# A change to a kernel

A Trainium2 kernel in Tile for eight cores. Each change is traced through the code before it is run; then its result is given, and at the end why.

## The inputs

From the reference program:

~~~python
kernel_name = 'mk_macaron_d1_jaxref_r8_138754'
~~~

The reference program's inputs, by name, type and shape, before any split over the cores:

~~~text
L0_attn_x: bfloat16 [2, 1024, 128]
L0_attn_Wq: bfloat16 [128, 128]
L0_attn_bq: bfloat16 [128]
L0_attn_Wk: bfloat16 [128, 1024]
L0_attn_bk: bfloat16 [1024]
L0_attn_Wv: bfloat16 [128, 1024]
L0_attn_bv: bfloat16 [1024]
L0_attn_Wo: bfloat16 [1024, 128]
L0_attn_bo: bfloat16 [128]
L0_attn_Wc: bfloat16 [8, 64]
L0_ffn_group_centroids: bfloat16 [8, 128]
L0_ffn_expert_centroids: bfloat16 [32, 128]
L0_ffn_bias: bfloat16 [32]
L0_ffn_wg: bfloat16 [32, 128, 256]
L0_ffn_wu: bfloat16 [32, 128, 256]
L0_ffn_wd: bfloat16 [32, 256, 128]
L0_ffn_sg: bfloat16 [128, 256]
L0_ffn_su: bfloat16 [128, 256]
L0_ffn_sd: bfloat16 [256, 128]
~~~

## The kernel

This version passes the check below.

~~~python
import contextlib
import numpy as np
import concourse.bass as bass
from concourse import mybir
F32 = mybir.dt.float32
BF = mybir.dt.bfloat16
AF = mybir.ActivationFunctionType
OP = mybir.AluOpType
AX = mybir.AxisListType
R8 = ("core_a", "core_b", "hbm")
GROUPS = [list(range(8))]
E, G, H, D = 32, 8, 256, 128
CAP = 320
def input_shard_spec():
    return {
        "L0_attn_x": (None, R8, None),
        "L0_attn_Wq": (None, R8),
        "L0_attn_bq": (R8,),
        "L0_attn_Wk": (None, R8),
        "L0_attn_Wv": (None, R8),
    }
def kernel(tc, ins, outs):
    nc = tc.nc
    st = contextlib.ExitStack()
    with st:
        st.enter_context(tc.manual_schedule(engines={mybir.EngineType.PE, mybir.EngineType.DVE}))
        clock = [0.0]
        chains = []
        def spawn(gen, delay=0.0):
            chains.append([clock[0] + delay, gen])
        nested = [False]
        def tick(dt):
            clock[0] += dt
            if nested[0]:
                return
            nested[0] = True
            due = [c for c in chains if c[0] <= clock[0]]
            for c in due:
                with tc.high_priority():
                    lat = next(c[1], None)
                if lat is None:
                    chains.remove(c)
                else:
                    c[0] = clock[0] + lat
            nested[0] = False
        def drain(gen):
            if nested[0]:
                for _ in gen:
                    pass
                chains[:] = [c for c in chains if c[1] is not gen]
            while any(c[1] is gen for c in chains):
                tick(0.25)
        cst = st.enter_context(tc.sbuf_pool(name="cst", bufs=1))
        sb = st.enter_context(tc.sbuf_pool(name="sb", bufs=1))
        ps = st.enter_context(tc.psum_pool(name="ps", bufs=1))
        dram = st.enter_context(tc.tile_pool(name="dram", bufs=3, space=bass.MemoryType.DRAM))
        def psA(name, shape=(128, 512), dt=F32):
            return ps.tile(list(shape), dt, name=name, tag="A", bufs=6)
        def psX(name, shape, dt=F32):
            return ps.tile(list(shape), dt, name=name, tag="X", bufs=2)
        def after(dmas, mm):
            for d in dmas:
                tc.add_manual_dep(d.ins, mm.ins.name, mybir.DependencyInfo(
                    mybir.DependencyClass.Sync, mybir.DependencyReason.DATA), reason="pace the weight loads")
        x_bf = cst.tile([128, 2, D], BF, name="x_bf")
        cent_bf = cst.tile([G + E, D], BF, name="cent_bf")
        sgu = cst.tile([128, 2, H], BF, name="sgu")
        bias_bf = cst.tile([128, E], BF, name="bias_bf")
        nc.sync.dma_start(out=x_bf[:], in_=ins["L0_attn_x"].rearrange("b p d -> p b d"))
        nc.scalar.dma_start(out=cent_bf[0:G, :], in_=ins["L0_ffn_group_centroids"][:, :])
        nc.sync.dma_start(out=cent_bf[G:, :], in_=ins["L0_ffn_expert_centroids"][:, :])
        nc.scalar.dma_start(out=bias_bf[:], in_=ins["L0_ffn_bias"][:].unsqueeze(0).broadcast_to([128, E]))
        nc.sync.dma_start(out=sgu[:, 0, :], in_=ins["L0_ffn_sg"][:, :])
        nc.sync.dma_start(out=sgu[:, 1, :], in_=ins["L0_ffn_su"][:, :])
        wg = cst.tile([128, E, H], BF, name="wg")
        wu = cst.tile([128, E, H], BF, name="wu")
        wd = cst.tile([128, E, 2, D], BF, name="wd")
        sd = cst.tile([128, 2, D], BF, name="sd")
        warm = cst.tile([128, 512], BF, name="warm")
        nc.vector.memset(warm[:], 0.0)
        dum = cst.tile([128, 1], F32, name="dum")
        nc.vector.memset(dum[:], 0.0)
        nc.scalar.activation(out=dum[:], in_=dum[:], func=AF.Silu)
        pwm = psA("pwm")
        def warmup(n):
            for _ in range(n):
                nc.tensor.matmul(pwm[:], lhsT=warm[:, 0:128], rhs=warm[:], start=True, stop=True)
        def wload(c0, c1):
            a = nc.sync.dma_start(out=wg[:, c0:c1, :], in_=ins["L0_ffn_wg"][c0:c1].rearrange("e d h -> d e h"))
            b = nc.sync.dma_start(out=wu[:, c0:c1, :], in_=ins["L0_ffn_wu"][c0:c1].rearrange("e d h -> d e h"))
            return [a, b]
        def wdload(c0, c1):
            return [nc.sync.dma_start(
                out=wd[:, c0:c1, :, :], in_=ins["L0_ffn_wd"][c0:c1].rearrange("e (p j) d -> p e j d", j=2))]
        wload(0, 2)
        wload(2, 4)
        wload(4, 8)
        nc.sync.dma_start(out=sd[:], in_=ins["L0_ffn_sd"].rearrange("(p j) d -> p j d", j=2))
        wload(8, 12)
        wload(12, 16)
        wload(16, 20)
        tab = np.zeros((8, 8, 128), np.float32)
        for r in range(8):
            tab[r, :r, :] = 1.0
        tabd = nc.inline_tensor(tab)
        rmask = cst.tile([8, 128], F32, name="rmask")
        pid = nc.sync.partition_id()
        nc.sync.dma_start(out=rmask[:], in_=tabd[bass.ds(pid, 1), :, :].rearrange("o k m -> (o k) m"))
        idb = cst.tile([128, 128], BF, name="idb")
        idf = cst.tile([128, 128], F32, name="idf")
        for t in (idb, idf):
            nc.gpsimd.memset(t[:], 0.0)
            nc.gpsimd.affine_select(out=t[:], in_=t[:], compare_op=OP.not_equal, fill=1.0, base=0,
                                    pattern=[[-1, 128]], channel_multiplier=1)
        cpow = cst.tile([128, 2], F32, name="cpow")
        nc.vector.memset(cpow[:], -0.5)
        ones_bf = cst.tile([128, 128], BF, name="ones_bf")
        nc.vector.memset(ones_bf[:], 1.0)
        ones8 = cst.tile([8, 128], F32, name="ones8")
        nc.vector.memset(ones8[:], 1.0)
        tri = cst.tile([128, 128], BF, name="tri")
        x0 = sb.tile([128, 2, D], F32, name="x0")
        def ln_stats(xt, bs, nm):
            n = len(bs)
            s6 = sb.tile([128, n, 6], F32, name="s6" + nm)
            mv = sb.tile([128, n, 2], F32, name="mv" + nm)
            rstd = sb.tile([128, n], F32, name="rstd" + nm)
            ve = sb.tile([128, n], F32, name="ve" + nm)
            for k, b in enumerate(bs):
                nc.vector.bn_stats(out=s6[:, k, :], in_=xt[:, b, :])
            for k, b in enumerate(bs):
                nc.vector.bn_aggr(out=mv[:, k, :], in_=s6[:, k, :])
            nc.vector.tensor_scalar(out=ve[:], in0=mv[:, :, 1], scalar1=1e-5, scalar2=None, op0=OP.add)
            nc.gpsimd.tensor_tensor(out=rstd[:], in0=ve[:], in1=cpow[:, 0:n], op=OP.pow)
            return mv, rstd
        ch = cst.tile([128, G + E], BF, name="ch")
        cl = cst.tile([128, G + E], BF, name="cl")
        def centroids():
            n = G + E
            c6 = sb.tile([n, 6], F32, name="c6")
            cmv = sb.tile([n, 2], F32, name="cmv")
            cn = sb.tile([n, D], F32, name="cn")
            css = sb.tile([n, 1], F32, name="css")
            crn = sb.tile([n, 1], F32, name="crn")
            nc.vector.bn_stats(out=c6[:], in_=cent_bf[:])
            nc.vector.bn_aggr(out=cmv[:], in_=c6[:])
            nc.vector.scalar_tensor_tensor(out=css[:], in0=cmv[:, 0:1], scalar=cmv[:, 0:1], in1=cmv[:, 1:2], op0=OP.mult, op1=OP.add)
            nc.vector.tensor_scalar(out=css[:], in0=css[:], scalar1=float(D), scalar2=1e-24, op0=OP.mult, op1=OP.max)
            nc.gpsimd.tensor_tensor(out=crn[:], in0=css[:], in1=cpow[0:n, 0:1], op=OP.pow)
            yield
            nc.vector.tensor_scalar(out=cn[:], in0=cent_bf[:], scalar1=cmv[:, 0:1], scalar2=crn[:], op0=OP.subtract, op1=OP.mult)
            pc = psA("pc", [128, n])
            nc.tensor.transpose(pc[:], cn[:], idf[0:n, 0:n])
            nc.scalar.copy(out=ch[:], in_=pc[:])
            nc.vector.tensor_tensor(out=cl[:], in0=pc[:], in1=ch[:], op=OP.subtract)
        class Moe:
            def __init__(self, xt, bs, nm, n_early, n_pe, chunks, prior=None, src=None):
                self.n_pe, self.chunks = n_pe, chunks
                self.xt, self.bs, self.nm, self.n_early, self.prior = xt, bs, nm, n_early, prior
                self.src = xt if src is None else src
                self.n = len(bs)
                self.W = 128 * self.n
                self.misc = psA
                self.acc = {}
                self.nacc = {b: 0 for b in bs}
            def stats(self):
                nm, n, W, xt = self.nm, self.n, self.W, self.src
                self.mv, self.rstd = ln_stats(xt, self.bs, nm)
                if xt is x_bf:
                    pr = psA("pr" + nm, [128, n, 128], BF)
                    for k, b in enumerate(self.bs):
                        nc.tensor.transpose(pr[:, k, :], xt[:, b, :], idb[:])
                    self.sT = [sb.tile([128, W], BF, name="xr" + nm)]
                    nc.scalar.copy(out=self.sT[0][:], in_=pr[:].rearrange("p k t -> p (k t)"))
            def normed(self):
                nm, n, W, xt, mv, rstd = self.nm, self.n, self.W, self.src, self.mv, self.rstd
                raw = xt is x_bf
                dt = BF if raw else F32
                xh = sb.tile([128, n, D], dt, name="xh" + nm)
                for k, b in enumerate(self.bs):
                    nc.vector.tensor_scalar(out=xh[:, k, :], in0=xt[:, b, :], scalar1=mv[:, k, 0:1],
                                            scalar2=rstd[:, k:k + 1], op0=OP.subtract, op1=OP.mult)
                self.xh = xh
            def turned(self):
                nm, n, W, xh = self.nm, self.n, self.W, self.xh
                raw = self.src is x_bf
                dt = BF if raw else F32
                ident = idb if raw else idf
                self.xT = sb.tile([128, W], BF, name="xT" + nm)
                pT = psA("pT" + nm, [128, n, 128], dt)
                for k in range(n):
                    nc.tensor.transpose(pT[:, k, :], xh[:, k, :], ident[:])
                pTf = pT[:].rearrange("p k t -> p (k t)")
                nc.scalar.copy(out=self.xT[:], in_=pTf)
                if not raw:
                    xTl = sb.tile([128, W], BF, name="xTl" + nm)
                    nc.vector.tensor_tensor(out=xTl[:], in0=pTf, in1=self.xT[:], op=OP.subtract)
                    self.sT = [self.xT, xTl]
            def inverse(self):
                nm, n, mv, rstd = self.nm, self.n, self.mv, self.rstd
                raw = self.src is x_bf
                n2 = sb.tile([128, n], F32, name="n2" + nm)
                self.inv = sb.tile([128, n], F32, name="inv" + nm)
                nc.gpsimd.tensor_tensor(out=n2[:], in0=rstd[:], in1=rstd[:], op=OP.mult)
                nc.gpsimd.tensor_tensor(out=n2[:], in0=n2[:], in1=mv[:, :, 1], op=OP.mult)
                nc.gpsimd.tensor_scalar(out=n2[:], in0=n2[:], scalar1=float(D), scalar2=1e-24, op0=OP.mult, op1=OP.max)
                nc.gpsimd.tensor_tensor(out=self.inv[:], in0=n2[:], in1=cpow[:, 0:n], op=OP.pow)
                if raw:
                    nc.gpsimd.tensor_tensor(out=self.inv[:], in0=self.inv[:], in1=rstd[:], op=OP.mult)
            def scores(self):
                nm, n = self.nm, self.n
                psc = self.misc("psc" + nm, [128, n, G + E])
                for k in range(n):
                    pairs = [(self.sT[0], ch), (self.sT[0], cl)] + [(t, ch) for t in self.sT[1:]]
                    for q, (t, c) in enumerate(pairs):
                        nc.tensor.matmul(psc[:, k, :], lhsT=t[:, k * 128:(k + 1) * 128], rhs=c[:],
                                         start=(q == 0), stop=(q == len(pairs) - 1))
                self.psc = psc
            def select(self):
                nm, n, sc = self.nm, self.n, self.psc
                t8 = sb.tile([128, n, 8], F32, name="t8" + nm)
                pen = sb.tile([128, n, G], F32, name="pen" + nm)
                bp = sb.tile([128, n, E], F32, name="bp" + nm)
                mk = sb.tile([128, n, E], F32, name="mk" + nm)
                e8 = sb.tile([128, n, 8], F32, name="e8" + nm)
                msk = sb.tile([128, n, E], BF, name="msk" + nm)
                self.msk = msk
                for k in range(n):
                    nc.vector.max(out=t8[:, k, :], in_=sc[:, k, 0:G])
                for k in range(n):
                    nc.vector.tensor_scalar(out=pen[:, k, :], in0=sc[:, k, 0:G], scalar1=t8[:, k, 3:4], scalar2=-1e9,
                                            op0=OP.is_lt, op1=OP.mult)
                for k in range(n):
                    nc.vector.tensor_tensor(
                        out=bp[:, k, :].rearrange("p (g q) -> p g q", q=4),
                        in0=bias_bf[:].rearrange("p (g q) -> p g q", q=4),
                        in1=pen[:, k, :].unsqueeze(2).broadcast_to([128, G, 4]), op=OP.add)
                for k in range(n):
                    nc.vector.scalar_tensor_tensor(out=mk[:, k, :], in0=sc[:, k, G:], scalar=self.inv[:, k:k + 1],
                                                   in1=bp[:, k, :], op0=OP.mult, op1=OP.add)
                for k in range(n):
                    nc.vector.max(out=e8[:, k, :], in_=mk[:, k, :])
                for k in range(n):
                    nc.vector.tensor_scalar(out=msk[:, k, :], in0=mk[:, k, :], scalar1=e8[:, k, 3:4], scalar2=None, op0=OP.is_ge)
                self.mk, self.e8 = mk, e8
            def count(self):
                nm, n, msk, mk, e8 = self.nm, self.n, self.msk, self.mk, self.e8
                pct = self.misc("pct" + nm, [1, n * E])
                nc.tensor.matmul(pct[:], lhsT=ones_bf[:, 0:1], rhs=msk[:].rearrange("p k e -> p (k e)"), start=True, stop=True)
                cnt = sb.tile([1, n * E], F32, name="cnt" + nm)
                self.cnts = sb.tile([8, n * E], F32, name="cnts" + nm)
                nc.vector.tensor_copy(out=cnt[:], in_=pct[:])
                with tc.collective(replica_groups=GROUPS, shared_outs=[self.cnts[:]], sems=1) as cc:
                    (recv,) = cc.sems
                    inc = cc.remote_dma_broadcast_einops(self.cnts[:], cnt[:], remote_sem=recv, repeat="R p f -> S (R p) f")
                    cc.wait_inc(recv, inc, acquire=[self.cnts[:]])
                nb = sb.tile([128, n], F32, name="nb" + nm)
                nc.gpsimd.tensor_scalar(out=nb[:], in0=e8[:, :, 0], scalar1=-0.5, scalar2=None, op0=OP.mult)
                th = sb.tile([128, n, E], F32, name="th" + nm)
                for k in range(n):
                    nc.scalar.activation(out=th[:, k, :], in_=mk[:, k, :], func=AF.Tanh, scale=0.5, bias=nb[:, k:k + 1])
                om = sb.tile([128, n, E], F32, name="om" + nm)
                self.exs = sb.tile([128, n, E], F32, name="exs" + nm)
                nc.gpsimd.tensor_scalar(out=om[:], in0=th[:], scalar1=-1.0, scalar2=1.0, op0=OP.mult, op1=OP.add)
                nc.gpsimd.tensor_scalar(out=th[:], in0=th[:], scalar1=1.0, scalar2=None, op0=OP.add)
                yield 1.4
                nc.vector.reciprocal(out=om[:], in_=om[:])
                nc.gpsimd.tensor_tensor(out=th[:], in0=th[:], in1=om[:], op=OP.mult)
                nc.gpsimd.tensor_tensor(out=self.exs[:], in0=th[:], in1=msk[:], op=OP.mult)
            def position(self):
                nm, n, W = self.nm, self.n, self.W
                pos = self.misc("pos" + nm, [128, n, E])
                for k, b in enumerate(self.bs):
                    mms = [(tri[:], self.msk[:, k, :]), (rmask[:], self.cnts[:, k * E:(k + 1) * E])]
                    if b == 1:
                        first = self.cnts[:, 0:E] if n == 2 else self.prior.cnts[:, 0:E]
                        mms.append((ones8[:], first))
                    for q, (l, r) in enumerate(mms):
                        self.pos_mm = nc.tensor.matmul(pos[:, k, :], lhsT=l, rhs=r, start=(q == 0), stop=(q == len(mms) - 1))
                self.pos = pos
                if self is A:
                    after(wdload(12, 20) + wdload(0, 4), self.pos_mm)
            def weigh(self):
                nm, n, pos = self.nm, self.n, self.pos
                fl = lambda t: t[:].rearrange("p k e -> p (k e)")
                den = sb.tile([128, n], F32, name="den" + nm)
                gk = sb.tile([128, n, E], F32, name="gk" + nm)
                gate = sb.tile([128, n, E], BF, name="gate" + nm)
                nc.vector.tensor_reduce(out=den[:], in_=self.exs[:], axis=AX.X, op=OP.add)
                nc.vector.reciprocal(out=den[:], in_=den[:])
                nc.vector.scalar_tensor_tensor(out=fl(gk), in0=fl(pos), scalar=float(CAP), in1=fl(self.exs), op0=OP.is_lt, op1=OP.mult)
                nc.vector.tensor_tensor(out=gate[:], in0=gk[:], in1=den[:].unsqueeze(2).broadcast_to([128, n, E]), op=OP.mult)
                self.gate = gate
            def gates(self):
                nm, n, W, gate = self.nm, self.n, self.W, self.gate
                e0, nk = self.n_early, self.n_pe
                self.gb = sb.tile([128, E, W], BF, name="gb" + nm, tag="gb%d" % n, bufs=3 - n)
                per = 512 // W
                for e in range(e0, e0 + nk, per):
                    pg = psA("pgb", [128, per, W])
                    for k in range(per):
                        for t in range(n):
                            nc.tensor.matmul(pg[:, k, t * 128:(t + 1) * 128],
                                             lhsT=gate[:, t, e + k:e + k + 1].broadcast_to([128, 128]), rhs=idb[:], start=True, stop=True)
                    nc.scalar.copy(out=self.gb[:, e:e + per, :], in_=pg[:])
                pgt = self.misc("pgt" + nm, [E, n, 128], BF)
                for k in range(n):
                    nc.tensor.transpose(pgt[:, k, :], gate[:, k, :], idb[:])
                gT = sb.tile([E, W], BF, name="gT" + nm)
                nc.vector.tensor_copy(out=gT[:], in_=pgt[:].rearrange("e k t -> e (k t)"))
                gd = dram.tile([E, W], BF, name="gd" + nm)
                nc.sync.dma_start(out=gd[:], in_=gT[:])
                reads = []
                for c, step in self.chunks:
                    reads.append(nc.sync.dma_start(out=self.gb[:, c:c + step, :],
                                      in_=gd[c:c + step, :].unsqueeze(0).broadcast_to([128, step, W])))
                if self is A:
                    after(wdload(4, 8) + wload(20, 24) + wdload(20, 24) + wdload(8, 12) + wload(24, 28) + wdload(24, 28)
                          + wload(28, 32) + wdload(28, 32), reads[0])
            def up(self, es, c0, c1, evac_u=False):
                w = c1 - c0
                m = len(es)
                N = m * 2 * w
                pgt = psA("pg")
                put = psA("pu")
                pg = pgt[:, 0:N].rearrange("p (e j t) -> p e j t", e=m, j=2)
                pu = put[:, 0:N].rearrange("p (e j t) -> p e j t", e=m, j=2)
                gated = es[0] is not None and es[0] >= self.n_early
                xg = None
                if gated:
                    xg = sb.tile([128, m, w], BF, name="xg", bufs=6)
                    e0 = es[0]
                    nc.gpsimd.tensor_tensor(out=xg[:], in0=self.xT[:, c0:c1].unsqueeze(1).broadcast_to([128, m, w]),
                                            in1=self.gb[:, e0:e0 + m, c0:c1], op=OP.mult)
                for k, e in enumerate(es):
                    wv_ = (sgu[:, 0, :] if e is None else wg[:, e, :]).rearrange("p (q j) -> p j q", j=2)
                    for j in range(2):
                        nc.tensor.matmul(pg[:, k, j, :], lhsT=wv_[:, j, :], rhs=self.xT[:, c0:c1], start=True, stop=True)
                for k, e in enumerate(es):
                    wv_ = (sgu[:, 1, :] if e is None else wu[:, e, :]).rearrange("p (q j) -> p j q", j=2)
                    for j in range(2):
                        self.last = nc.tensor.matmul(pu[:, k, j, :], lhsT=wv_[:, j, :],
                                                     rhs=(xg[:, k, :] if gated else self.xT[:, c0:c1]), start=True, stop=True)
                def post():
                    s = sb.tile([128, 512], BF, name="s", bufs=4)
                    nc.scalar.activation(out=s[:, 0:N], in_=pgt[:, 0:N], func=AF.Silu)
                    if es[0] is None or gated:
                        h = sb.tile([128, 512], BF, name="h", bufs=6)
                    else:
                        h = sb.tile([128, 512], BF, name="hraw", bufs=20)
                    uin = put
                    if evac_u:
                        uin = sb.tile([128, 512], BF, name="u", bufs=4)
                        nc.scalar.copy(out=uin[:, 0:N], in_=put[:, 0:N])
                    nc.vector.tensor_tensor(out=h[:, 0:N], in0=s[:, 0:N], in1=uin[:, 0:N], op=OP.mult)
                    return h[:, 0:N].rearrange("p (e j t) -> p e j t", e=m, j=2)
                return post
            def gate_h(self, es, h, c0, c1):
                w = c1 - c0
                m = len(es)
                if True:
                    hg = sb.tile([128, m, 2, w], BF, name="hg", bufs=4)
                    for k, e in enumerate(es):
                        nc.vector.tensor_tensor(out=hg[:, k], in0=h[:, k],
                                                in1=self.gb[:, e, c0:c1].unsqueeze(1).broadcast_to([128, 2, w]), op=OP.mult)
                    return hg
            def down(self, es, h, c0, c1):
                w = c1 - c0
                for k, e in enumerate(es):
                    for j in range(2):
                        wj = sd[:, j, :] if e is None else wd[:, e, j, :]
                        for t in range(w // 128):
                            b = self.bs[c0 // 128 + t]
                            if b not in self.acc:
                                self.acc[b] = psX("acc" + self.nm, [128, 128])
                            n = self.nacc[b]
                            mm = nc.tensor.matmul(self.acc[b][:], lhsT=h[:, k, j, t * 128:(t + 1) * 128], rhs=wj,
                                             start=(n == 0), stop=(n == 2 * (E + 1) - 1))
                            self.nacc[b] += 1
                            self.last = mm
            def finish(self, b, xo):
                nc.vector.scalar_tensor_tensor(out=xo, in0=self.acc[b][:], scalar=0.5, in1=self.xt[:, b, :], op0=OP.mult, op1=OP.add)
            def chain(self):
                self.stats()
                yield 1.1
                self.normed()
                self.inverse()
                yield 0.25
                self.turned()
                yield 0.6
                yield from self.routing()
            def routing(self):
                self.scores()
                yield 0.2
                self.select()
                yield 1.6
                yield from self.count()
                yield 2.2
                self.position()
                yield 0.25
                self.weigh()
                yield 0.4
                self.gates()
        x1 = sb.tile([128, 2, D], F32, name="x1")
        NA = 12
        NJ = 20
        A = Moe(x0, [0, 1], "a", n_early=NA, n_pe=4, chunks=[(16, 4), (0, 4), (4, 8), (20, 12)], src=x_bf)
        class Stream:
            def __init__(self):
                self.wait, self.acts, self.nu = [], [], 0
            def act(self, lag):
                while len(self.wait) > lag:
                    M, es, post, c0, c1, keep = self.wait.pop(0)
                    h = post()
                    if keep is not None:
                        keep(es, h)
                    else:
                        self.acts.append((M, es, h, c0, c1))
            def downs(self, lag):
                while len(self.acts) > lag:
                    M, es, h, c0, c1 = self.acts.pop(0)
                    M.down(es, h, c0, c1)
                    for b in M.bs:
                        if M.nacc.get(b) == 2 * (E + 1):
                            del M.nacc[b]
                            M.done(b)
                    tick(0.26 if len(es) * (c1 - c0) > 128 else 0.13)
            def unit(self, M, es, c0, c1, keep=None, dt=0.53):
                self.nu += 1
                post = M.up(es, c0, c1, evac_u=(self.nu % 2 == 0))
                self.wait.append((M, es, post, c0, c1, keep))
                tick(dt)
                self.act(1)
            def early(self, M, lst, n, c0, c1):
                for _ in range(min(n, len(lst))):
                    es, h = lst.pop(0)
                    self.acts.append((M, es, M.gate_h(es, h, c0, c1), c0, c1))
            def flush(self):
                self.act(0)
                yield 0.9
                while self.acts:
                    self.downs(len(self.acts) - 1)
                    yield 0.1
        warmup(18)
        A.stats()
        cen = centroids()
        next(cen)
        warmup(4)
        A.normed()
        A.turned()
        for _ in cen:
            pass
        A.inverse()
        nc.gpsimd.tensor_copy(out=x0[:], in_=x_bf[:])
        nc.gpsimd.affine_select(out=tri[:], in_=ones_bf[:], compare_op=OP.is_gt, fill=0.0, base=0,
                                pattern=[[1, 128]], channel_multiplier=-1)
        S = Stream()
        early = [[], []]
        def keep_a(es, h):
            for b in range(2):
                early[b].append((es, h[:, :, :, b * 128:(b + 1) * 128]))
        S.unit(A, [None], 0, 256)
        spawn(A.routing())
        tick(0)
        for e in range(NA):
            S.unit(A, [e], 0, 256, keep=keep_a, dt=0.7)
        while not hasattr(A, "gb"):
            tick(0.25)
        for e in range(NA, NJ):
            S.unit(A, [e], 0, 256)
            if e >= NA + 2:
                for b in range(2):
                    S.early(A, early[b], 1, b * 128, (b + 1) * 128)
            S.downs(4)
        wk = cst.tile([128, 128], BF, name="wk")
        wv = cst.tile([128, 128], BF, name="wv")
        wq = cst.tile([128, 16], BF, name="wq")
        bq = cst.tile([128, 2], BF, name="bq")
        wo = cst.tile([128, 8, D], BF, name="wo")
        bvT = cst.tile([128, 8], BF, name="bvT")
        bo = cst.tile([1, D], BF, name="bo")
        wcbd = cst.tile([128, 128], BF, name="wcbd")
        kw = cst.tile([128, 128], BF, name="kw")
        wqp = cst.tile([128, 2, 128], BF, name="wqp")
        bqp = cst.tile([128, 2], F32, name="bqp")
        kb = cst.tile([128, 1], F32, name="kb")
        bob = cst.tile([128, D], F32, name="bob")
        vsb = cst.tile([128, 16, 2, 65], BF, name="vsb")
        onef = cst.tile([1, 128], F32, name="onef")
        nc.gpsimd.memset(wcbd[:], 0.0)
        nc.gpsimd.memset(bq[:], 0.0)
        def attn_loads(mm):
            def ld(**kw):
                after([nc.sync.dma_start(**kw)], mm)
            with nc.allow_non_contiguous_dma(reason="small weights"):
                ld(out=wk[:], in_=ins["L0_attn_Wk"][:, :])
                ld(out=wv[:], in_=ins["L0_attn_Wv"][:, :])
                ld(out=wq[:], in_=ins["L0_attn_Wq"][:, :])
                ld(out=wo[:], in_=ins["L0_attn_Wo"].rearrange("(r k) d -> k r d", k=128))
                ld(out=bvT[:], in_=ins["L0_attn_bv"].rearrange("(r k) -> k r", k=128))
                ld(out=bo[:], in_=ins["L0_attn_bo"][:].unsqueeze(0))
                for h in range(2):
                    ld(out=wcbd[64 * h:64 * h + 64, 32 * h:32 * h + 8], in_=ins["L0_attn_Wc"].rearrange("d l -> l d"))
                    ld(out=bq[32 * h:32 * h + 8, h:h + 1], in_=ins["L0_attn_bq"][8 * h:8 * h + 8].unsqueeze(1))
        def attn_setup():
            nc.gpsimd.memset(wqp[:], 0.0)
            nc.gpsimd.memset(vsb[:, :, :, 64:65], 1.0)
            nc.gpsimd.memset(kb[:], 0.0)
            nc.gpsimd.memset(onef[:], 1.0)
            for h in range(2):
                nc.gpsimd.tensor_copy(out=wqp[:, h, 32 * h:32 * h + 8], in_=wq[:, 8 * h:8 * h + 8])
            nc.gpsimd.tensor_copy(out=bqp[:], in_=bq[:])
            pw = psA("pw", [128, 128], BF)
            nc.tensor.transpose(pw[:], wk[:], idb[:])
            wkT = sb.tile([128, 128], BF, name="wkT")
            nc.scalar.copy(out=wkT[:], in_=pw[:])
            yield 0.6
            pk = psA("pk", [128, 128])
            nc.tensor.matmul(pk[:], lhsT=wkT[:], rhs=wcbd[:], start=True, stop=True)
            nc.scalar.copy(out=kw[:], in_=pk[:])
            yield 0.3
            pb = psA("pb", [1, 128])
            for r in range(8):
                nc.tensor.matmul(pb[:], lhsT=bvT[:, r:r + 1], rhs=wo[:, r, :], start=(r == 0), stop=(r == 7))
            br = sb.tile([1, 128], F32, name="br")
            nc.vector.tensor_tensor(out=br[:], in0=pb[:], in1=bo[:], op=OP.add)
            yield 0.6
            pbb = psA("pbb", [128, 128])
            nc.tensor.matmul(pbb[:], lhsT=onef[:], rhs=br[:], start=True, stop=True)
            nc.scalar.copy(out=bob[:], in_=pbb[:])
        hT = [cst.tile([128, 128], BF, name=f"hT{b}") for b in range(2)]
        hA = [cst.tile([128, 8, 128], BF, name=f"hA{b}") for b in range(2)]
        x1b = sb.tile([128, 2, D], F32, name="x1b")
        def gather_h(b):
            A.finish(b, x1[:, b, :])
            mv, rstd = ln_stats(x1, [b], f"h{b}")
            yield 1.9
            xh = sb.tile([128, D], BF, name="xhb", bufs=2)
            nc.vector.tensor_scalar(out=xh[:], in0=x1[:, b, :], scalar1=mv[:, 0, 0:1],
                                    scalar2=rstd[:, 0:1], op0=OP.subtract, op1=OP.mult)
            yield 0.25
            pT = psA("pTb", [128, 128], BF)
            nc.tensor.transpose(pT[:], xh[:], idb[:])
            nc.vector.tensor_copy(out=hT[b][:], in_=pT[:])
            with tc.collective(replica_groups=GROUPS, shared_outs=[hA[b][:]], sems=1) as cc:
                (recv,) = cc.sems
                inc = cc.remote_dma_broadcast_einops(hA[b][:], hT[b][:], remote_sem=recv, repeat="R p f -> S p R f")
                cc.wait_inc(recv, inc, acquire=[hA[b][:]])
        gather = [gather_h(b) for b in range(2)]
        A.done = lambda b: spawn(gather[b])
        attn_loads(A.last)
        for b in range(2):
            c0, c1 = b * 128, (b + 1) * 128
            for e in range(NJ, E, 2):
                S.unit(A, [e, e + 1], c0, c1)
                S.early(A, early[b], 2 if e == NJ + 2 else 1, c0, c1)
                S.downs(3)
                if b == 1 and e == NJ + 4:
                    spawn(attn_setup())
            S.early(A, early[b], 99, c0, c1)
        qm = [cst.tile([128, 8, 2, 128], BF, name=f"qm{b}") for b in range(2)]
        kt = [cst.tile([128, 1024], BF, name=f"kt{b}") for b in range(2)]
        yT = [cst.tile([128, 1024], BF, name=f"yT{b}") for b in range(2)]
        yTr = [cst.tile([128, 8, 128], BF, name=f"yTr{b}") for b in range(2)]
        def proj(b, c):
            hf = hA[b][:].rearrange("p r t -> p (r t)")
            cs = slice(c * 512, (c + 1) * 512)
            for h in range(2):
                pq = psA("pq")
                nc.tensor.matmul(pq[:], lhsT=wqp[:, h, :], rhs=hf[:, cs], start=True, stop=True)
                qo = qm[b][:, c * 4:c * 4 + 4, h, :]
                qi = pq[:].rearrange("p (i t) -> p i t", i=4)
                if h == 0 and b == 0 and c == 0:
                    nc.scalar.activation(out=qo, in_=qi, func=AF.Identity, bias=bqp[:, h:h + 1])
                else:
                    nc.vector.tensor_scalar(out=qo, in0=qi, scalar1=bqp[:, h:h + 1], scalar2=None, op0=OP.add)
            pkk = psA("pkk")
            nc.tensor.matmul(pkk[:], lhsT=kw[:], rhs=hf[:, cs], start=True, stop=True)
            if b == 0 and c == 0:
                nc.scalar.activation(out=kt[b][:, cs], in_=pkk[:], func=AF.Identity, bias=kb[:])
            else:
                nc.vector.tensor_scalar(out=kt[b][:, cs], in0=pkk[:], scalar1=kb[:], scalar2=None, op0=OP.add)
            pv = psA("pv", [128, 4, 2, 64])
            for jj in range(4):
                j8 = c * 4 + jj
                nc.tensor.matmul(pv[:, jj, :, :].rearrange("p h l -> p (h l)"), lhsT=hf[:, j8 * 128:(j8 + 1) * 128],
                                 rhs=wv[:], start=True, stop=True)
            nc.vector.tensor_copy(out=vsb[:, b * 8 + c * 4:b * 8 + c * 4 + 4, :, 0:64], in_=pv[:])
            tick(1.0)
        def attend(b, then, mids):
            blocks = [(i, j) for i in range(8) for j in range(i + 1)]
            where = {}
            todo = list(range(8))
            late = []
            def finish(i):
                while len(late) >= 2:
                    drain(late[0])
                pyx = psX("py", [128, 512])
                py = pyx[:, 0:130].rearrange("p (h c) -> p h c", h=2)
                for h in range(2):
                    for j in range(i + 1):
                        pt, q = where[i, j]
                        nc.tensor.matmul(py[:, h, :], lhsT=pt[:, q, h, :], rhs=vsb[:, b * 8 + j, h, :],
                                         start=(j == 0), stop=(j == i))
                rs = sb.tile([128, 2], F32, name="rs", bufs=3)
                nc.vector.reciprocal(out=rs[:], in_=py[:, :, 64])
                ys = sb.tile([128, 2, 64], BF, name="ys", bufs=3)
                nc.vector.tensor_tensor(out=ys[:], in0=py[:, :, 0:64], in1=rs[:].unsqueeze(2).broadcast_to([128, 2, 64]), op=OP.mult)
                def turn():
                    pyt = pyx[:, 256:320].bitcast(BF)
                    nc.tensor.transpose(pyt, ys[:].rearrange("p h l -> p (h l)"), idb[:])
                    nc.vector.tensor_copy(out=yT[b][:, i * 128:(i + 1) * 128], in_=pyt)
                    late.pop(0)
                    if i == 7:
                        spawn(then)
                        yield 0
                    yield from ()
                late.append(turn())
                spawn(late[-1], 1.0)
                tick(0.09 * (i + 1))
            nch = len(blocks) // 2
            LAG = 4
            for c in range(nch + LAG):
                if c < nch:
                    blk = blocks[c * 2:(c + 1) * 2]
                    pS = psA("pS", [128, 2, 256])
                    pt = sb.tile([128, 2, 2, 128], BF, name="pt", bufs=16)
                    for q, (i, j) in enumerate(blk):
                        where[i, j] = (pt, q)
                        nc.tensor.matmul(pS[:, q, :], lhsT=kt[b][:, j * 128:(j + 1) * 128],
                                         rhs=qm[b][:, i, :, :].rearrange("p h t -> p (h t)"), start=True, stop=True)
                    nc.scalar.activation(out=pt[:].rearrange("p n h t -> p n (h t)"), in_=pS[:], func=AF.Exp, scale=0.125)
                    for q, (i, j) in enumerate(blk):
                        if i == j:
                            nc.gpsimd.affine_select(out=pt[:, q, :, :], in_=pt[:, q, :, :], compare_op=OP.is_ge, fill=0.0,
                                                    base=0, pattern=[[0, 2], [1, 128]], channel_multiplier=-1)
                    tick(0.27)
                if c in mids:
                    mids[c]()
                done = (c - LAG + 1) * 2
                while todo and (todo[0] + 1) * (todo[0] + 2) // 2 <= done:
                    finish(todo.pop(0))
        def exchange_y(b):
            with tc.collective(replica_groups=GROUPS, shared_outs=[yTr[b][:]], sems=1) as cc:
                (recv,) = cc.sems
                inc = cc.remote_dma_broadcast_einops(yTr[b][:], yT[b][:].rearrange("p (s f) -> p s f", s=8), remote_sem=recv,
                                                     rearrange="R p S f -> S p R f")
                cc.wait_inc(recv, inc, acquire=[yTr[b][:]])
        x2 = sb.tile([128, 2, D], F32, name="x2")
        def out_proj(b):
            pa = psA("pao", [128, 128])
            for r in range(8):
                nc.tensor.matmul(pa[:], lhsT=yTr[b][:, r, :], rhs=wo[:, r, :], start=(r == 0), stop=(r == 7))
            return pa
        x3 = sb.tile([128, 2, D], BF, name="x3")
        xall = [cst.tile([128, 8, 128], BF, name=f"xall{b}") for b in range(2)]
        NE = [16, 16]
        CH = [(24, 8), (0, 16)]
        C = [Moe(x2, [0], "c", n_early=NE[0], n_pe=8, chunks=CH)]
        C.append(Moe(x2, [1], "d", n_early=NE[1], n_pe=8, chunks=CH, prior=C[0]))
        def prep(b):
            exchange_y(b)
            nc.gpsimd.tensor_tensor(out=x1b[:, b, :], in0=x1[:, b, :], in1=bob[:], op=OP.add)
            yield 2.6
            pa = out_proj(b)
            yield 0.5
            nc.vector.tensor_tensor(out=x2[:, b, :], in0=pa[:], in1=x1b[:, b, :], op=OP.add)
            yield from C[b].chain()
        def second():
            while gather[1] in [c[1] for c in chains] or S.acts:
                tick(0.25)
            proj(1, 0)
        prep0, prep1 = prep(0), prep(1)
        drain(gather[0])
        spawn(S.flush())
        tick(0)
        nc.scalar.activation(out=dum[:], in_=dum[:], func=AF.Exp)
        proj(0, 0)
        attend(0, prep0, {1: lambda: proj(0, 1), 13: second})
        attend(1, prep1, {1: lambda: proj(1, 1)})
        def emit_out(b):
            with tc.collective(replica_groups=GROUPS, shared_outs=[xall[b][:]], sems=1) as cc:
                (recv,) = cc.sems
                inc = cc.remote_dma_broadcast_einops(xall[b][:], x3[:, b, :], remote_sem=recv, repeat="R p f -> S p R f")
                cc.wait_inc(recv, inc, acquire=[xall[b][:]])
            nc.sync.dma_start(out=outs[0][b].rearrange("(r p) d -> p r d", r=8), in_=xall[b][:])
        for M, b in ((C[0], 0), (C[1], 1)):
            M.done = lambda b, M=M: (M.finish(b, x3[:, b, :]), emit_out(b))
        nc_early = [[], []]
        for b in range(2):
            M = C[b]
            while not hasattr(M, "mk"):
                tick(0.25)
            lst = nc_early[b]
            keep = lambda es, h, lst=lst: lst.append((es, h))
            S.unit(M, [None], 0, 128)
            for e in range(0, M.n_early, 2):
                S.unit(M, [e, e + 1], 0, 128, keep=keep)
                S.downs(max(0, 2 - e // 2))
            while not hasattr(M, "gb"):
                tick(0.25)
            for e in range(M.n_early, E, 2):
                S.unit(M, [e, e + 1], 0, 128)
                if e >= M.n_early + 2:
                    S.early(M, lst, 1, 0, 128)
                S.downs(3)
            S.early(M, lst, 99, 0, 128)
        for _ in S.flush():
            pass
~~~

## The check

Each version is built for the chip and then run in the instruction-level simulator with its race detector on. The run must end, and the outputs must be finite and agree with the reference within bounds. A version can fail by a data race, a semaphore race, a deadlock, NaN or inf, wrong values, a read of memory that it has not written, or a refusal by the build. The simulator fills memory that was never written with NaN and refuses most reads of bytes that still belong to an earlier tile. Tile gives a tile its slot at its first write; tiles of one tag take their slots in the order in which the code first writes them, while other ready work may be reordered; a deadlock over slots is found when the kernel is built.

## Change 1, to the kernel above

~~~diff
--- before.py
+++ after.py
@@ -159,6 +159,8 @@
                 self.xt, self.bs, self.nm, self.n_early, self.prior = xt, bs, nm, n_early, prior
                 self.src = xt if src is None else src
                 self.n = len(bs)
+                self.slow = 1.0
+                self.ngated = 0
                 self.W = 128 * self.n
                 self.misc = psA
                 self.acc = {}
@@ -201,9 +203,9 @@
                 raw = self.src is x_bf
                 n2 = sb.tile([128, n], F32, name="n2" + nm)
                 self.inv = sb.tile([128, n], F32, name="inv" + nm)
-                nc.gpsimd.tensor_tensor(out=n2[:], in0=rstd[:], in1=rstd[:], op=OP.mult)
-                nc.gpsimd.tensor_tensor(out=n2[:], in0=n2[:], in1=mv[:, :, 1], op=OP.mult)
-                nc.gpsimd.tensor_scalar(out=n2[:], in0=n2[:], scalar1=float(D), scalar2=1e-24, op0=OP.mult, op1=OP.max)
+                nc.vector.tensor_tensor(out=n2[:], in0=rstd[:], in1=rstd[:], op=OP.mult)
+                nc.vector.scalar_tensor_tensor(out=n2[:], in0=n2[:], scalar=float(D), in1=mv[:, :, 1], op0=OP.mult, op1=OP.mult)
+                nc.vector.tensor_scalar(out=n2[:], in0=n2[:], scalar1=1e-24, scalar2=None, op0=OP.max)
                 nc.gpsimd.tensor_tensor(out=self.inv[:], in0=n2[:], in1=cpow[:, 0:n], op=OP.pow)
                 if raw:
                     nc.gpsimd.tensor_tensor(out=self.inv[:], in0=self.inv[:], in1=rstd[:], op=OP.mult)
@@ -246,7 +248,9 @@
             def count(self):
                 nm, n, msk, mk, e8 = self.nm, self.n, self.msk, self.mk, self.e8
                 pct = self.misc("pct" + nm, [1, n * E])
-                nc.tensor.matmul(pct[:], lhsT=ones_bf[:, 0:1], rhs=msk[:].rearrange("p k e -> p (k e)"), start=True, stop=True)
+                mm = nc.tensor.matmul(pct[:], lhsT=ones_bf[:, 0:1], rhs=msk[:].rearrange("p k e -> p (k e)"), start=True, stop=True)
+                if self is A:
+                    after(wdload(12, 16) + wdload(0, 4), mm)
                 cnt = sb.tile([1, n * E], F32, name="cnt" + nm)
                 self.cnts = sb.tile([8, n * E], F32, name="cnts" + nm)
                 nc.vector.tensor_copy(out=cnt[:], in_=pct[:])
@@ -267,6 +271,10 @@
                 nc.vector.reciprocal(out=om[:], in_=om[:])
                 nc.gpsimd.tensor_tensor(out=th[:], in0=th[:], in1=om[:], op=OP.mult)
                 nc.gpsimd.tensor_tensor(out=self.exs[:], in0=th[:], in1=msk[:], op=OP.mult)
+                yield 1.0
+                self.den = sb.tile([128, n], F32, name="den" + nm)
+                nc.vector.tensor_reduce(out=self.den[:], in_=self.exs[:], axis=AX.X, op=OP.add)
+                nc.vector.reciprocal(out=self.den[:], in_=self.den[:])
             def position(self):
                 nm, n, W = self.nm, self.n, self.W
                 pos = self.misc("pos" + nm, [128, n, E])
@@ -279,15 +287,13 @@
                         self.pos_mm = nc.tensor.matmul(pos[:, k, :], lhsT=l, rhs=r, start=(q == 0), stop=(q == len(mms) - 1))
                 self.pos = pos
                 if self is A:
-                    after(wdload(12, 20) + wdload(0, 4), self.pos_mm)
+                    after(wdload(16, 20) + wdload(4, 8), self.pos_mm)
             def weigh(self):
                 nm, n, pos = self.nm, self.n, self.pos
                 fl = lambda t: t[:].rearrange("p k e -> p (k e)")
-                den = sb.tile([128, n], F32, name="den" + nm)
+                den = self.den
                 gk = sb.tile([128, n, E], F32, name="gk" + nm)
                 gate = sb.tile([128, n, E], BF, name="gate" + nm)
-                nc.vector.tensor_reduce(out=den[:], in_=self.exs[:], axis=AX.X, op=OP.add)
-                nc.vector.reciprocal(out=den[:], in_=den[:])
                 nc.vector.scalar_tensor_tensor(out=fl(gk), in0=fl(pos), scalar=float(CAP), in1=fl(self.exs), op0=OP.is_lt, op1=OP.mult)
                 nc.vector.tensor_tensor(out=gate[:], in0=gk[:], in1=den[:].unsqueeze(2).broadcast_to([128, n, E]), op=OP.mult)
                 self.gate = gate
@@ -315,7 +321,7 @@
                     reads.append(nc.sync.dma_start(out=self.gb[:, c:c + step, :],
                                       in_=gd[c:c + step, :].unsqueeze(0).broadcast_to([128, step, W])))
                 if self is A:
-                    after(wdload(4, 8) + wload(20, 24) + wdload(20, 24) + wdload(8, 12) + wload(24, 28) + wdload(24, 28)
+                    after(wload(20, 24) + wdload(8, 12) + wdload(20, 24) + wload(24, 28) + wdload(24, 28)
                           + wload(28, 32) + wdload(28, 32), reads[0])
             def up(self, es, c0, c1, evac_u=False):
                 w = c1 - c0
@@ -330,7 +336,9 @@
                 if gated:
                     xg = sb.tile([128, m, w], BF, name="xg", bufs=6)
                     e0 = es[0]
-                    nc.gpsimd.tensor_tensor(out=xg[:], in0=self.xT[:, c0:c1].unsqueeze(1).broadcast_to([128, m, w]),
+                    eng = nc.vector if self.ngated < 2 else nc.gpsimd
+                    self.ngated += 1
+                    eng.tensor_tensor(out=xg[:], in0=self.xT[:, c0:c1].unsqueeze(1).broadcast_to([128, m, w]),
                                             in1=self.gb[:, e0:e0 + m, c0:c1], op=OP.mult)
                 for k, e in enumerate(es):
                     wv_ = (sgu[:, 0, :] if e is None else wg[:, e, :]).rearrange("p (q j) -> p j q", j=2)
@@ -381,21 +389,22 @@
             def finish(self, b, xo):
                 nc.vector.scalar_tensor_tensor(out=xo, in0=self.acc[b][:], scalar=0.5, in1=self.xt[:, b, :], op0=OP.mult, op1=OP.add)
             def chain(self):
+                slow = self.slow
                 self.stats()
-                yield 1.1
+                yield 1.1 * slow
                 self.normed()
+                yield 0.25 * slow
+                self.turned()
                 self.inverse()
-                yield 0.25
-                self.turned()
-                yield 0.6
+                yield 0.6 * slow
                 yield from self.routing()
             def routing(self):
                 self.scores()
                 yield 0.2
                 self.select()
-                yield 1.6
+                yield 1.6 * self.slow
                 yield from self.count()
-                yield 2.2
+                yield 1.2 * self.slow
                 self.position()
                 yield 0.25
                 self.weigh()
@@ -404,7 +413,7 @@
         x1 = sb.tile([128, 2, D], F32, name="x1")
         NA = 12
         NJ = 20
-        A = Moe(x0, [0, 1], "a", n_early=NA, n_pe=4, chunks=[(16, 4), (0, 4), (4, 8), (20, 12)], src=x_bf)
+        A = Moe(x0, [0, 1], "a", n_early=NA, n_pe=8, chunks=[(0, 4), (4, 8), (20, 4), (24, 8)], src=x_bf)
         class Stream:
             def __init__(self):
                 self.wait, self.acts, self.nu = [], [], 0
@@ -574,19 +583,20 @@
                     nc.scalar.activation(out=qo, in_=qi, func=AF.Identity, bias=bqp[:, h:h + 1])
                 else:
                     nc.vector.tensor_scalar(out=qo, in0=qi, scalar1=bqp[:, h:h + 1], scalar2=None, op0=OP.add)
+                yield 0.5
             pkk = psA("pkk")
             nc.tensor.matmul(pkk[:], lhsT=kw[:], rhs=hf[:, cs], start=True, stop=True)
             if b == 0 and c == 0:
                 nc.scalar.activation(out=kt[b][:, cs], in_=pkk[:], func=AF.Identity, bias=kb[:])
             else:
                 nc.vector.tensor_scalar(out=kt[b][:, cs], in0=pkk[:], scalar1=kb[:], scalar2=None, op0=OP.add)
+            yield 0.5
             pv = psA("pv", [128, 4, 2, 64])
             for jj in range(4):
                 j8 = c * 4 + jj
                 nc.tensor.matmul(pv[:, jj, :, :].rearrange("p h l -> p (h l)"), lhsT=hf[:, j8 * 128:(j8 + 1) * 128],
                                  rhs=wv[:], start=True, stop=True)
             nc.vector.tensor_copy(out=vsb[:, b * 8 + c * 4:b * 8 + c * 4 + 4, :, 0:64], in_=pv[:])
-            tick(1.0)
         def attend(b, then, mids):
             blocks = [(i, j) for i in range(8) for j in range(i + 1)]
             where = {}
@@ -657,7 +667,9 @@
         NE = [16, 16]
         CH = [(24, 8), (0, 16)]
         C = [Moe(x2, [0], "c", n_early=NE[0], n_pe=8, chunks=CH)]
+        C[0].slow = 1.2
         C.append(Moe(x2, [1], "d", n_early=NE[1], n_pe=8, chunks=CH, prior=C[0]))
+        C[1].slow = 1.5
         def prep(b):
             exchange_y(b)
             nc.gpsimd.tensor_tensor(out=x1b[:, b, :], in0=x1[:, b, :], in1=bob[:], op=OP.add)
@@ -667,17 +679,24 @@
             nc.vector.tensor_tensor(out=x2[:, b, :], in0=pa[:], in1=x1b[:, b, :], op=OP.add)
             yield from C[b].chain()
         def second():
+            yield from proj(0, 1)
             while gather[1] in [c[1] for c in chains] or S.acts:
-                tick(0.25)
-            proj(1, 0)
+                yield 0.5
+            yield 2.6
+            yield from proj(1, 0)
+            yield from proj(1, 1)
         prep0, prep1 = prep(0), prep(1)
         drain(gather[0])
         spawn(S.flush())
         tick(0)
         nc.scalar.activation(out=dum[:], in_=dum[:], func=AF.Exp)
-        proj(0, 0)
-        attend(0, prep0, {1: lambda: proj(0, 1), 13: second})
-        attend(1, prep1, {1: lambda: proj(1, 1)})
+        for _ in proj(0, 0):
+            pass
+        sec = second()
+        spawn(sec)
+        attend(0, prep0, {})
+        drain(sec)
+        attend(1, prep1, {})
         def emit_out(b):
             with tc.collective(replica_groups=GROUPS, shared_outs=[xall[b][:]], sems=1) as cc:
                 (recv,) = cc.sems
~~~

### Trace

1. The hunks in order, without judgement.
 - `Moe.__init__`: Python fields `slow` and `ngated`.
 - `inverse`: three ops on `n2` move from `nc.gpsimd` to `nc.vector`; the `pow` stays on GpSimd.
 - `count`: for A, `wdload(12, 16)` and `wdload(0, 4)` are tied to the count matmul; `self.den` is now made here after `yield 1.0`.
 - `position`, `weigh`, `gates`: `wd` loads regrouped; `den` read from `self.den`.
 - `up`: the first two gated `xg` products of each Moe go to VectorE.
 - `chain`, `routing`: delays scaled; `inverse` after `turned`; 2.2 becomes 1.2.
 - `A`: `n_pe=8` and new chunks of `gb`.
 - `proj`: becomes a generator with yields; its `tick(1.0)` goes.
 - `C[0].slow`, `C[1].slow`.
 - `second` and the attend calls: projections run as the chain `sec`; `mids` is empty. This alters the order of tag "A" and tag "X" tiles on PE.

2. `inverse`. `n2 = rstd*rstd`, then `(n2*D)*mv[:, :, 1]`, then max with 1e-24: the same quantity as before. All operands are SBUF tiles on VectorE, and `mv` and `rstd` are written in full by `ln_stats`. `select` reads `self.inv`, and `routing` follows `inverse` in both `chain` and the main text. Closed.

3. `den`. Who writes it before `weigh`? `yield from self.count()` must end before `position` and `weigh`, and the reduce sits in `count`'s tail after `exs`. That order closes it.

4. Weights. The `wd` ranges now are 12-16, 0-4, 16-20, 4-8, 8-12, 20-24, 24-28, 28-32: all 32 experts once. `wload` keeps 0-20 up front, then 20-24, 24-28, 28-32. The `gb` of A: PE fills 12..19 with `per = 512 // 256 = 2`, four trips; DMA fills 0-4, 4-12, 20-24, 24-32. Every slice has a writer.

5. `xg` on VectorE: SBUF bf16 inputs from partition 0, legal. For A, the first two gated units are e=12 and e=13, reached after `hasattr(A, "gb")`, and the PE part of `gb` comes from ScalarE copies issued earlier. No cycle shows there.

6. Does `attend(0)` read `qm`, `kt` or `vsb` before `proj(0, 1)` writes them? Let T be the clock at `tick(0)` after `spawn(S.flush())`. The generator `proj(0, 0)` is exhausted with no tick, so `attend` begins at T, with `sec` due at T. Chunk c ticks 0.27. At c=0 (0.27) `sec` issues h=0, next 0.77. At c=2 (0.81) it issues h=1, next 1.31. At c=4 it issues `pkk`. Chunk 5 holds blocks 10 and 11, (4,0) and (4,1), needing `qm` of i=4 and `kt` of j=0,1: both written. `kt` for j=4 is needed at chunk 7. Closed.

7. The lost `tick(1.0)` calls also drove `S.flush()`. What did they protect? Tag "X" has `bufs=2`, holding the two `acc` tiles of A and then the `py` tiles. `acc` of b=1 is freed only by `A.finish(1, ...)`, spawned through `A.done` after that accumulator's last down.

8. Downs left at the flush. Each `early[b]` got 12 entries; e=14..19 takes 6 from each. In the b=1 loop, e=20 takes 1, e=22 takes 2, and e=24, 26, 28 take 1 each: 6, none left. After e=30, `S.downs(3)` leaves the units [26,27], the last early one, and [28,29]. `wait` holds [30,31], which `act(0)` in `flush` appends. Four downs remain, and the fourth completes `nacc[1] == 2 * (E + 1)`.

9. Old clock: `flush` runs `act(0)` at T and is next due at T+0.9. `proj(0, 0)` ticked 1.0, so the first down was issued before chunk 0. The second and third came at chunks 0 and 1, and the `tick(1.0)` of `proj(0, 1)` in `mids[1]` issued the fourth. All preceded `finish(0)` at c=4.

10. New clock, in units after T. A nested tick inside `downs` advances the clock but runs nothing.
 - c=0,1,2: 0.27, 0.54, 0.81; flush not due.
 - c=3: 1.08; down [26,27], nested +0.26 gives 1.34; next 1.44.
 - c=4: 1.61; the early down, one expert by 128, +0.13 gives 1.74; next 1.84. `done = (4-4+1)*2 = 2`, so `finish(0)` runs: `py` matmuls, turn 0 spawned for 2.74, `tick(0.09)` gives 1.83. Flush at 1.84 is not due.
 - c=5: 2.10; down [28,29], +0.26 gives 2.36; next 2.46. `done = 4`, and i=1 needs 3, so `finish(1)` runs now.

11. State at `finish(1)`. `late` holds one entry, so `while len(late) >= 2` does not drain. `py` of i=1 is first written by PE matmuls at this point. Slots of "X": one passed from `acc` of b=0, freed in the drained `gather[0]`, to `py` of i=0; the other is still `acc` of b=1. The down [30,31], issued at 2.46 or later, still has to write that accumulator, and `A.finish(1)` has to read it. Could `py` of i=0 free its slot instead? Its `pyt` lies in the same tile, `pyx[:, 256:320]`, and the transpose of turn 0 is due at 2.74, also later in program order.

12. Could PE take the later down first? `tc.manual_schedule(engines={PE, DVE})` leaves PE in the order written; `tc.high_priority()` is wrapped round chains in the passing code too, where order comes from the clock. The Trainium skill states that matmuls start and complete in program order. Thus `py` of i=1 waits for a slot whose two possible releases both depend on PE instructions behind it. The margin is not a float tie: `finish(1)` comes at 2.36, against 2.46 and 2.74.

13. Remaining places. `drain(sec)` before `attend(1)` would put both `proj(1, *)` ahead of their readers. `second` waits for `gather[1]` to leave `chains` and for `S.acts` to empty; the last down spawns `gather[1]` in the same call, so no gap lies between those tests. The semaphores come from unchanged collective blocks.

14. Weighing: the arithmetic of steps 2 to 6 holds, and no race or unwritten read showed. The slot cycle on tag "X" is fixed by Python-time clocks, hence the same on every schedule, and would be met while the kernel is built. The forecast is a deadlock over the two "X" slots; the remaining doubt is whether the manual order of PE binds as read.

Verdict before the run: it deadlocks (chance of passing: 9 in 100).

### Result

The version deadlocked.

~~~text
concourse.bass_interp.DeadlockException: Deadlock detected!
Tile py_1127 (needed by I-1128, InstMatmult from kernel.py::613) is waiting for a slot of tag 'X' of pool 'ps' (bufs=2); all of that tag's slots are held by acca_525, py_1111.
If the tiles on a line above must be live at the same time, raise bufs= for their tag or give some of them another tag.
Core 0, ins I-1129, InstMatmult from kernel.py::613 deadlocked waiting for instruction I-1128, InstMatmult from kernel.py::613 to start in instruction I-1129
Core 0, ins I-1130, InstMatmult from kernel.py::613 deadlocked waiting for instruction I-1129, InstMatmult from kernel.py::613 to start in instruction I-1130
Core 0, ins I-1133, InstReciprocal from kernel.py::616 deadlocked waiting for instruction I-1129, InstMatmult from kernel.py::613 to complete in instruction I-1133
Core 0, ins I-1133, InstReciprocal from kernel.py::616 deadlocked waiting for instruction I-1131, InstMatmult from kernel.py::613 to complete in instruction I-1133
Core 0, ins I-1135, InstTensorTensor from kernel.py::618 deadlocked waiting for instruction I-1129, InstMatmult from kernel.py::613 to complete in instruction I-1135
Core 0, ins I-1135, InstTensorTensor from kernel.py::618 deadlocked waiting for instruction I-1131, InstMatmult from kernel.py::613 to complete in instruction I-1135
Core 0, ins I-1135, InstTensorTensor from kernel.py::618 deadlocked waiting for instruction I-1133, InstReciprocal from kernel.py::616 to complete in instruction I-1135
Core 0, ins I-1136, InstMatmult from kernel.py::385 deadlocked waiting for instruction I-
~~~

## Trying a fix

Steps 7 to 12 found this fault. `py_1127` is the `py` of `finish(1)`. Its first matmul, I-1128, waits on tag 'X' (bufs=2), held by `acca_525`, A's accumulator for b=1, and `py_1111` of `finish(0)`. The dropped `tick(1.0)` set it off; all of `S.flush()` has to precede `attend(0)`.

~~~diff
--- before.py
+++ after.py
@@ -688,5 +688,6 @@
         prep0, prep1 = prep(0), prep(1)
         drain(gather[0])
-        spawn(S.flush())
+        fl = S.flush()
+        spawn(fl)
         tick(0)
         nc.scalar.activation(out=dum[:], in_=dum[:], func=AF.Exp)
@@ -695,4 +696,5 @@
         sec = second()
         spawn(sec)
+        drain(fl)
         attend(0, prep0, {})
         drain(sec)
~~~

`drain(fl)` ticks until the flush is exhausted, so the four downs and the first part of `gather[1]`, with `A.finish(1)`, precede every `py`. Both X slots can then free without later PE work. During the drain `sec` issues `proj(0, 1)`, before its readers; each of its tag A tiles is evacuated in the same step. The accumulators of C come well after the last turns. What remains is a second fault in the regrouped loads or gates, which the build deadlock would have hidden. Chance of passing: 82 in 100.

The patched version passed the check.

The pass confirms that putting the flush ahead of `attend(0)` cures the deadlock; the patched version was not run on a chip. "all of `S.flush()` has to precede `attend(0)`" is too strong: the passing kernel wrote three downs inside `attend(0)`, and it is enough that the last down and `A.finish` precede `py` of i=1. The drain gives up interleaving the flush and `proj(0, 1)` with the first chunks.

## Why change 1 failed

The rule comes from the message: a tile waits until a slot of its tag is free. On a PE kept in written order, the PE work that the release of at least one slot needs must therefore be written before the waiting tile's first matmul. A last read on another engine may be written later, as long as nothing in front of it on that engine waits for the new tile. Before the change, the `tick(1.0)` calls in `proj(0, 0)` and in `proj(0, 1)` at `mids[1]`, with the ticks of chunks 0 and 1, drove the leftover downs out ahead of `finish(0)`. No assertion guarded that order.

On a chip. The build stops while the instructions are being ordered, so no program exists and nothing reaches a chip.

The trace in hindsight. Steps 10 and 11 decided it, and they hold, as does the old order in step 9. The doubt left in step 14, whether the manual PE order binds, is settled by the message: I-1129 waits for I-1128 to start, and I-1136, a matmul of `down` (line 385) written after I-1128, is stuck too. What I-1136 waits for is cut off in the print. The arithmetic, weight and `gb` edits of steps 2 to 5 stay in the patched version, so the check did not object to them. No second fault showed.

To carry over. When a change removes clock ticks or turns inline work into a delayed chain in a hand-ordered kernel, replay the clock and check that, for each tile of a shared PSUM tag, the work in the kept order that the release of some slot needs is still written before that tile's first write.
